# A change to a kernel

A Trainium2 kernel in raw Bass. Each change is traced through the code before it is run; then its result is given, and at the end why.

## The inputs

From the reference program:

~~~python
kernel_name = 'mk_adj_resnorm_d2_adj_r2_a6fed8'
_drawn_inputs = setup_inputs
def setup_inputs(seed: int=0):
    np.random.seed(seed)
    _w = jnp.asarray
    def _rec_inputs():
        import jax
        import jax.numpy as jnp
        _gk = jax.random.key(seed)
        x = -0.0005207 + 1.001 * jax.random.normal(jax.random.fold_in(_gk, 1), (4096, 128), jnp.float32)
        _a = jax.random.bernoulli(jax.random.fold_in(_gk, 2), 0.000976562, (4096, 4096))
        _a = jnp.logical_or(_a, jnp.swapaxes(_a, -1, -2))
        _a = jnp.logical_or(_a, jnp.eye(4096, dtype=bool))
        adj = _a.astype(jnp.int32)
        return (x, adj)
    x, adj = _rec_inputs()
    def _L0_gnn_setup():
        import jax, jax.numpy as jnp
        import numpy as np
        N = 4096
        D_IN = 128
        D_HID = 128
        D_OUT = 128
        key = jax.random.key(seed)
        k_x, k_a, k_q, k_k, k_v = jax.random.split(key, 5)
        X = jax.random.normal(k_x, (N, D_IN), dtype=jnp.float32)
        A = jax.random.randint(k_a, (N, N), 0, 2, dtype=jnp.int32)
        A = A * (1 - jnp.eye(N, dtype=jnp.int32))
        Wq = jax.random.normal(k_q, (D_IN, D_HID), dtype=jnp.float32) / 10.0
        Wk = jax.random.normal(k_k, (D_IN, D_HID), dtype=jnp.float32) / 10.0
        Wv = jax.random.normal(k_v, (D_IN, D_OUT), dtype=jnp.float32) / 10.0
        return {'X': X, 'A': A, 'Wq': Wq, 'Wk': Wk, 'Wv': Wv}
    _L0_gnn_all = _L0_gnn_setup()
    _L0_gnn_in = {k: v for k, v in _L0_gnn_all.items() if k in ('Wq', 'Wk', 'Wv')}
    del _L0_gnn_all
    def _L1_gnn_setup():
        import jax, jax.numpy as jnp
        import numpy as np
        N = 4096
        D_IN = 128
        D_OUT = 128
        NEG_INF = -9000000000000000.0
        key = jax.random.key(seed)
        k1, k2, k3, k4 = jax.random.split(key, 4)
        node_features = jax.random.normal(k1, (N, D_IN), dtype=jnp.float32)
        adjacency_matrix = jax.random.randint(k2, (N, N), 0, 2, dtype=jnp.int32)
        W = jax.random.normal(k3, (D_OUT, D_IN), dtype=jnp.float32) / np.sqrt(D_IN)
        b_W = jnp.zeros((D_OUT,), dtype=jnp.float32)
        a_vec = jax.random.normal(k4, (2 * D_OUT,), dtype=jnp.float32) / np.sqrt(2 * D_OUT)
        b_a = jnp.zeros((1,), dtype=jnp.float32)
        return {'node_features': node_features, 'adjacency_matrix': adjacency_matrix, 'W': W, 'b_W': b_W, 'a_vec': a_vec, 'b_a': b_a}
    _L1_gnn_all = _L1_gnn_setup()
    _L1_gnn_in = {k: v for k, v in _L1_gnn_all.items() if k in ('W', 'b_W', 'a_vec', 'b_a')}
    del _L1_gnn_all
    return {'x': x, 'adj': adj, 'L0_gnn_Wq': _L0_gnn_in['Wq'], 'L0_gnn_Wk': _L0_gnn_in['Wk'], 'L0_gnn_Wv': _L0_gnn_in['Wv'], 'L1_gnn_W': _L1_gnn_in['W'], 'L1_gnn_b_W': _L1_gnn_in['b_W'], 'L1_gnn_a_vec': _L1_gnn_in['a_vec'], 'L1_gnn_b_a': _L1_gnn_in['b_a']}
def setup_inputs(seed=0):
    import zlib
    import numpy as np
    out = dict(_drawn_inputs(seed))
    spreads = {'L1_gnn_b_W': (0.0, 0.1)}
    factors = {}
    for name, (base, spread) in spreads.items():
        noise = np.random.default_rng([zlib.crc32(name.encode()), seed]).standard_normal(out[name].shape)
        drawn = base * np.exp(spread * noise) if base else spread * noise
        out[name] = jnp.asarray(drawn.astype(out[name].dtype))
    for name, factor in factors.items():
        out[name] = (out[name] * factor).astype(out[name].dtype)
    return out
~~~

## The kernel

This version passes the check below. Parts that the changes do not touch are left out, as marked.

~~~python
from contextlib import ExitStack
import numpy as np
import concourse.bass as bass
from concourse import mybir
F32 = mybir.dt.float32
F16 = mybir.dt.float16
F8 = mybir.dt.float8e4
I32 = mybir.dt.int32
ALU = mybir.AluOpType
ACT = mybir.ActivationFunctionType
AX = mybir.AxisListType.X
P = 128
EPS = 1e-5
SLOPE = 0.2
MAX_EXP = 13.5
MAX_F = 1.7
# ... lines 17 to 24 stand in the diff
    T = N // P
    Q = 4
    QUADS = T // Q
    G = 4
    TG = T // G
    GW = TG * P
    HW = GW // 2
    U = 16
    S = G * U
    CW = 1024
    PW = 512
    CHUNKS = N // CW
    PARTS = 4
    LOADS = PARTS * CHUNKS * G
    SLOTS = 8
    NA = 3
# ... lines 41 to 60 stand in the diff
    ba_11 = b_a.rearrange("(a d) -> a d", a=1)
    with ExitStack() as ctx:
        def sb(name, shape, dt=F32):
            return ctx.enter_context(nc.sbuf_tensor(name, shape, dt))
        def sem(name):
            return ctx.enter_context(nc.semaphore(name))
        banks = ctx.enter_context(nc.psum_tensor("banks", [P, 8, 512], F32))
        bank = [banks[:, i, :] for i in range(8)]
        def wide(i):
            return banks[:, i:i + 2, :].rearrange("p b c -> p (b c)")
        def quad(i):
# ... lines 72 to 84 stand in the diff
        wv = sb("wv", [P, D])
        w_nat = sb("w_nat", [P, D])
        acol = sb("acol", [P, 2])
        bcol = sb("bcol", [P, 1])
        brow = sb("brow", [1, D])
        ba = sb("ba", [1, 1])
        u = sb("u", [P, 2])
        bb = sb("bb", [P, 2])
        cs = sb("cs", [P, 2])
# ... lines 94 to 103 left out
        xhat_st = sb("xhat_st", [P, T, D + 2])
        xhat, st_cols = xhat_st[:, :, 0:D], xhat_st[:, :, D:D + 2]
# ... lines 106 to 108 left out
        R = sb("R", [P, 2, GW])
# ... lines 110 to 117 left out
        centre_u = sb("centre_u", [P, D + 2])
        centre = centre_u[:, 0:D]
        m0_t = sb("m0_t", [P, D])
        m0c_um = sb("m0c_um", [P, D + 2])
        w_tc = sb("w_tc", [P, D])
        brow_c = sb("brow_c", [1, D])
# ... lines 124 to 142 stand in the diff
        frstd = sb("frstd", [P, 2, Q])
        diag = sb("diag", [P, T], I32)
        ext = sb("ext", [P, 4])
        checks = sb("checks", [P, T + 4])
        held = sb("held", [P, 1])
# ... lines 148 to 153 stand in the diff
        a_loaded = [sem(f"a_loaded{k}") for k in range(SLOTS)]
        consts_ready = sem("consts_ready")
        vec_const = sem("vec_const")
        pe_const = sem("pe_const")
        norm_ready = sem("norm_ready")
        xt_ready = sem("xt_ready")
        xt_copied = sem("xt_copied")
        y0_ready = sem("y0_ready")
        y0_kept = sem("y0_kept")
        bn_ready = sem("bn_ready")
        moments_ready = sem("moments_ready")
        rv_ready = sem("rv_ready")
        rstd_ready = sem("rstd_ready")
        xhat_ready = sem("xhat_ready")
        xhat_later = sem("xhat_later")
# ... lines 169 to 177 stand in the diff
        at_ready = sem("at_ready")
# ... lines 179 to 191 left out
        out_ready = sem("out_ready")
# ... lines 193 to 201 stand in the diff
            else:
                eng.wait_ge(xhat_later, i - 1)
        def group_at(slot, offset):
            g, rest = divmod(slot - offset, U)
            return g - 1 if rest == 0 and 1 <= g < G else None
        def quad_tiles(i):
            return slice(Q * i, Q * (i + 1))
        with nc.Block() as block:
            @block.sync
            def _(sp):
                def load_x(i):
                    sp.dma_start(x_sb[:, quad_tiles(i), :], x_t[:, i, :, :]).then_inc(x_loaded[i], 16)
                def load(m):
# ... lines 215 to 220 left out
                    sp.dma_start(a_parts[:, m % SLOTS, :, :],
                                 adj_t[:, 2 * g + h, :, col:col + PW]).then_inc(a_loaded[m % SLOTS], 16)
                def store(g, q):
                    if 2 * g + q < 2 * G - 1:
                        sp.wait_ge(out_ready, 2 * g + q + 1)
# ... lines 226 to 247 stand in the diff
                for m in range(SLOTS, LOADS):
# ... lines 249 to 256 left out
            def _(pool):
# ... lines 258 to 264 left out
                nc.gpsimd.affine_select(out=centre, in_=centre, compare_op=ALU.not_equal, fill=1.0 - 1.0 / D,
                                        base=0, pattern=[[-1, P]], channel_multiplier=1).then_inc(consts_ready, 1)
                nc.gpsimd.affine_select(out=last_row[:, :], in_=last_row[:, :], compare_op=ALU.not_equal, fill=-1.0,
                                        base=1 - P, pattern=[[0, P]], channel_multiplier=1).then_inc(consts_ready, 1)
                nc.gpsimd.memset(e_last[0:1, P - 1:P], 1.0).then_inc(consts_ready, 1)
# ... lines 270 to 282 stand in the diff
                    pool.wait_ge(rstd_ready, i + 1)
# ... lines 284 to 289 stand in the diff
                    pool.wait_ge(exps_ready, 3 * i + 1)
# ... lines 291 to 293 left out
                    nc.gpsimd.tensor_tensor(f[:, :, 0:D - 1], xhat[:, ts, 0:D - 1],
# ... lines 295 to 301 left out
                def finish(g, q):
# ... lines 303 to 316 left out
                    nc.gpsimd.tensor_tensor(out_sb[:, quad_tiles(q), :], y[:, quad_tiles(q), :],
                                            frstd[:, q, :].unsqueeze(2).broadcast_to([P, Q, D]),
                                            ALU.mult).then_inc(out_ready, 1)
                root(0)
# ... lines 321 to 330 stand in the diff
            @block.scalar
# ... lines 332 to 337 stand in the diff
                        act.wait_ge(y0_ready, i - 3)
                    nc.scalar.copy(x_tr[:, i % 4, :], ps_xt[i][:, :]).then_inc(xt_copied, 1)
                def keep(i):
                    act.wait_ge(y0_ready, i + 1)
# ... lines 342 to 350 stand in the diff
                                         scale=SLOPE - 1).then_inc(exps_ready, 1)
                    nc.scalar.activation(cr_exp[:, 1, ts], st_cols[:, ts, 0], ACT.Exp, bias=bias[:, 3:4],
                                         scale=1 - SLOPE).then_inc(exps_ready, 1)
                def rows(g, h, src):
# ... lines 355 to 362 stand in the diff
                    act.wait_ge(a_loaded[m % SLOTS], 16 * (m // SLOTS + 1))
                    if n >= 2:
# ... lines 365 to 371 stand in the diff
                        act.wait_ge(fin_mm, 2 * g)
                    nc.scalar.copy(acc_t[:, h * HW:(h + 1) * HW], ps_acc[g % 2][h][:, :]).then_inc(acc_copied, 1)
                def squares(g, q):
# ... lines 375 to 379 left out
                                                   accum_out=ss[:, q, r:r + 1])
# ... lines 381 to 408 stand in the diff
                    if (g := group_at(slot, ACC_AT)) is not None:
# ... lines 410 to 420 left out
                for k in range(2):
                    cols = slice(k * HW // 2, (k + 1) * HW // 2)
# ... lines 423 to 430 left out
                for r in range(2):
                    ins = nc.scalar.activation(out_sb[:, Q + r, :], y[:, Q + r, :], ACT.Copy,
                                               scale=frstd[:, 1, r:r + 1])
                ins.then_inc(out_scaled, 1)
            @block.vector
            def _(dve):
                done = [0]
                def step(ins, s=vec_const):
                    done[0] += 1
                    ins.then_inc(s, 1)
                    dve.wait_ge(s, done[0])
# ... lines 442 to 466 stand in the diff
                                            ALU.mult).then_inc(vec_const, 1)
                    nc.vector.tensor_scalar(bias[:, 1:2], norm_u[:, :], -0.5 * D ** 0.5, float(np.log(V_SCALE)),
                                            ALU.mult, ALU.add).then_inc(vec_const, 1)
                    done[0] += 2
                    step(nc.vector.scalar_tensor_tensor(out=bias[:, 2:3], in0=norm_u[:, :], scalar=D ** 0.5,
                                                        in1=cs[:, 0:1], op0=ALU.mult, op1=ALU.add))
                    nc.vector.tensor_scalar(bias[:, 3:4], bias[:, 2:3], 1 - SLOPE, None,
                                            ALU.mult).then_inc(vec_const, 1)
                    nc.vector.tensor_copy(w2c_den[:, D:D + 1], ident[:, P - 1:P]).then_inc(vec_const, 1)
                    done[0] += 2
                    assert done[0] == BIASES
                def weights2(n):
                    dve.wait_ge(pe_const, 6 + n)
                    if n == 0:
                        step(nc.vector.tensor_copy(w_tc[:, :], ps_w2[:, 0:D]))
                        step(nc.vector.tensor_copy(brow_c[:, :], ps_w2[0:1, D:2 * D]))
                        assert done[0] == ROWS_READY
# ... lines 484 to 540 stand in the diff
                    if b == 0:
                        dve.wait_ge(at_ready, s + 1)
# ... lines 543 to 553 stand in the diff
                    dve.wait_ge(fin_mm, 2 * g + q + 1)
                    nc.vector.reciprocal(rden[:, q, :], ps[:, :, D]).then_inc(rden_ready, 1)
                def residuals(g, q, ps, rs):
# ... lines 557 to 561 left out
                    for r in rs:
                        ins = nc.vector.scalar_tensor_tensor(out=y[:, Q * q + r, :], in0=ps[:, r, 0:D],
# ... lines 564 to 567 left out
                def variances(g, q):
                    n = 2 * g + q
# ... lines 570 to 597 stand in the diff
                                divisors(g, q, quad(2 * (g % 2)))
                            if b == 1 and (g := group_at(slot, at)) is not None:
                                residuals(g, q, quad(2 * (g % 2)), (0, 1))
                            if b == 0 and (g := group_at(slot, at + 1)) is not None:
# ... lines 602 to 644 left out
                nc.vector.tensor_scalar(frv[:, T - Q:T - 2], ss[:, 1, 0:2], 1.0 / D, EPS, ALU.mult,
                                        ALU.add).then_inc(frv_last, 1)
                dve.wait_ge(bn_ready, QUADS + 1)
                nc.vector.scalar_tensor_tensor(out=moments[:, 0, 2:4], in0=bn[:, 2:4, 2], scalar=D * EPS,
# ... lines 649 to 655 stand in the diff
                nc.vector.tensor_scalar(checks[:, 0:T], frv[:, :], FLT_MAX, None, ALU.is_le).then_inc(verdict, 1)
# ... lines 657 to 667 left out
                nc.vector.tensor_scalar(flag[:, :], ps_row[0:1, 0:1], total, None, ALU.not_equal).then_inc(verdict, 1)
                dve.wait_ge(verdict, 14)
            @block.tensor
            def _(pe):
# ... lines 672 to 682 stand in the diff
                    ins.then_inc(xt_ready, 1)
                def layer0(i):
                    pe.wait_ge(xt_copied, i + 1)
                    if i == 0:
                        pe.wait_ge(vec_const, M0_READY)
                    elif i == 2:
                        pe.wait_ge(xhat_ready, 1)
                    elif i > 2:
                        pe.wait_ge(y0_kept, i - 2)
                    for q in range(Q):
                        ins = nc.tensor.matmul(ps_y0[i][:, q, 0:D + 2], x_tr[:, i % 4, q * P:(q + 1) * P],
                                               m0c_um[:, :], start=True, stop=True)
# ... lines 695 to 705 stand in the diff
                        ins = nc.tensor.transpose(dst[:, q * P:(q + 1) * P],
# ... lines 707 to 728 stand in the diff
                    else:
                        pe.wait_ge(vec_const, ROWS_READY)
                        nc.tensor.matmul(ps_w2[:, 0:D], less_last[:, :], w_tc[:, :], start=True, stop=False)
                        nc.tensor.matmul(ps_w2[:, 0:D], e_last[:, :], brow_c[:, :], start=False,
                                         stop=True).then_inc(pe_const, 1)
                def turn(s):
# ... lines 735 to 745 stand in the diff
                        ins = nc.tensor.transpose(ps_at[s % NA][:, r * P:(r + 1) * P],
                                                  a16[:, n % 2, r, c // 2, :, c % 2], ident16[:, :])
                    ins.then_inc(at_ready, 1)
                def sums(s):
# ... lines 750 to 756 stand in the diff
                            pe.wait_ge(y_ready, 2 * (g - 1))
# ... lines 758 to 763 left out
                def products(s, b, h):
                    g, t = divmod(s, U)
                    k, j = 2 * s + b, 2 * t + b
                    cols = slice(h * HW, (h + 1) * HW)
# ... lines 768 to 802 left out
                x_turned(0)
                weights()
# ... lines 805 to 840 stand in the diff
                                 stop=True).then_inc(verdict_pe, 1)
# ... lines 842 to 878 left out
        with nc.Block() as block:
            @block.tensor
            def _(pe):
                with if_general(pe):
# ... lines 883 to 897 left out
                    def by_cols(w, bias_row):
                        for i in range(QUADS):
                            for q in range(Q):
                                t = Q * i + q
                                dst = bank[0][:, q * P:(q + 1) * P]
# ... lines 903 to 947 left out
                    def keep(dst):
                        kept[0] += 1
                        act.wait_ge(g_made, kept[0])
                        nc.scalar.copy(dst, bank[0][:, :]).then_inc(g_kept, 1)
# ... lines 952 to 1008 left out
                            def step(ins):
                                done[0] += 1
                                ins.then_inc(g_vec[n], 1)
                                dve.wait_ge(g_vec[n], ROWS[n] * t + done[0])
# ... lines 1013 to 1082 left out
~~~

## The check

Each version is built for the chip and then run in the instruction-level simulator with its race detector on. The run must end, and the outputs must be finite and agree with the reference within bounds. A version can fail by a data race, a semaphore race, a deadlock, NaN or inf, wrong values, a read of memory that it has not written, or a refusal by the build. The simulator fills memory that was never written with NaN and refuses most reads of bytes that still belong to an earlier tile.

## Change 1, to the kernel above

~~~diff
--- before.py
+++ after.py
@@ -17,8 +17,8 @@
 V_SCALE = 1024.0
 FLT_MAX = float(np.finfo(np.float32).max)
 NEG = 9e15
-ONE = 128.0
-HIGH_BITS = -8192
+CODE_SCALE, CODE_BIAS = 255.0, -254.0
+BELOW = 1 - 2.0 ** -11
 def graph_layers(nc, x, adj, Wq, Wk, Wv, W, b, a_vec, b_a, out, force_general=False):
     N, D = x.shape
     assert D == P and N == 4096
@@ -41,20 +41,19 @@
     NE = 8
     CONV_AHEAD = 6
     HALVED = 3
-    TURN, COPY, MULTIPLY, KEEP = -8, -7, -6, -5
-    STATS, VARY0, EXPS, PACK = -4, -3, -2, -1
+    FIRST = QUADS - 4
+    W2_AT, W2_KEPT_AT = (5, 8), (8, 11)
     SPREAD_AT, R_AT = (11, 13), (12, 14)
     ACC_AT, PROJECT_AT, FIN_AT, SQUARE_AT, VARY_AT = 4, 5, 8, 10, 12
     NEXT_HALF = 3
-    U_READY, BB_READY, M0_READY, CS_READY, BIASES = 4, 6, 8, 9, 14
+    U_READY, BB_READY, CENTRE_READY, CS_READY, M0_READY, BIASES = 4, 5, 7, 8, 9, 14
     ROWS_READY, W2_READY = 16, 17
     x_t = x.rearrange("(i p q) d -> p i q d", p=P, q=Q)
     out_t = out.rearrange("(i p q) d -> p i q d", p=P, q=Q)
     adj_t = adj.rearrange("(i p q) n -> p i q n", p=P, q=Q)
     x_nat = x.rearrange("(t p) d -> p t d", p=P)
     out_nat = out.rearrange("(t p) d -> p t d", p=P)
-    a1_col = a_vec[0:D].rearrange("(p c) -> p c", c=1)
-    a2_col = a_vec[D:2 * D].rearrange("(p c) -> p c", c=1)
+    a_cols = a_vec.rearrange("(c p) -> p c", p=D)
     b_col = b.rearrange("(p c) -> p c", c=1)
     b_row = b.rearrange("(a d) -> a d", a=1)
     diagonal = adj.rearrange("i j -> (i j)")[0:N * N:N + 1].rearrange("(t p) -> p t", p=P)
@@ -72,13 +71,14 @@
             return banks[:, i:i + 2, :].rearrange("p b (h c) -> p (b h) c", h=2)
         ps_acc = [[bank[0], bank[1]], [bank[2], bank[3]]]
         ps_y0 = [quad(2), quad(0)] + [quad(2)] * (QUADS - 2)
-        ps_xt = [bank[7], bank[4]] * 2 + [bank[7]] * (QUADS - 4)
+        ps_xt = [bank[7], bank[4], bank[6], bank[6]] + [bank[7]] * (QUADS - 4)
         ps_at = [bank[4 + i][:, :].bitcast(F16) for i in range(NA)]
         ps_code = [bank[4 + i][:, :].bitcast(F8).rearrange("p (n b) -> p n b", b=2) for i in range(NA)]
         ps_row = bank[7]
         ps_u = bank[5]
         ps_m0 = bank[6]
-        ps_w2 = bank[6]
+        ps_cs = bank[3]
+        ps_w2 = bank[7]
         ident = sb("ident", [P, P])
         ident16 = sb("ident16", [P, P], F16)
         ones = sb("ones", [P, P])
@@ -124,19 +124,19 @@
         w2c_den = sb("w2c_den", [P, D + 1])
         bn = sb("bn", [P, Q, 6])
         moments = sb("moments", [P, 2, Q])
+        mean_var = sb("mean_var", [P, 2, Q, 2])
         rv = sb("rv", [P, 2, Q])
         rstd = sb("rstd", [P, 2, Q])
         norm_u = sb("norm_u", [P, 1])
         bias = sb("bias", [P, 4])
         minus_half = sb("minus_half", [P, 1])
         half = sb("half", [P, 1])
+        code_bias = sb("code_bias", [P, 1])
         v_exp = sb("v_exp", [P, T])
         cr_exp = sb("cr_exp", [P, 2, T])
-        cr_high = sb("cr_high", [P, 2, T], I32)
         cr_word = sb("cr_word", [P, 2, T])
         cr_half = cr_word[:, :, :].rearrange("p k t -> p (k t)").bitcast(F16).rearrange(
             "p (k t h) -> p k t h", k=2, h=2)
-        c_word = sb("c_word", [P, T])
         rden = sb("rden", [P, 2, Q])
         ss = sb("ss", [P, 2, Q])
         frv = sb("frv", [P, T])
@@ -148,6 +148,7 @@
         w_loaded = sem("w_loaded")
         wv_loaded = sem("wv_loaded")
         avec_loaded = sem("avec_loaded")
+        bcol_loaded = sem("bcol_loaded")
         biases_loaded = sem("biases_loaded")
         diag_loaded = sem("diag_loaded")
         x_loaded = [sem(f"x_loaded{i}") for i in range(QUADS)]
@@ -169,9 +170,9 @@
         exps_ready = sem("exps_ready")
         feat_ready = sem("feat_ready")
         parts_ready = sem("parts_ready")
-        high_ready = sem("high_ready")
+        aggr_ready = sem("aggr_ready")
+        cols_ready = sem("cols_ready")
         words_ready = sem("words_ready")
-        c_ready = sem("c_ready")
         row_ready = sem("row_ready")
         r_ready = sem("r_ready")
         codes_ready = sem("codes_ready")
@@ -193,9 +194,6 @@
         stored = [sem(f"stored{q}") for q in range(2)]
         verdict = sem("verdict")
         verdict_pe = sem("verdict_pe")
-        def quad_at(slot, offset, first=2):
-            i, odd = divmod(slot - offset, 2)
-            return i if not odd and first <= i < QUADS else None
         def wait_xhat(eng, i):
             if i < 2:
                 eng.wait_ge(xhat_ready, i + 1)
@@ -226,22 +224,17 @@
                     else:
                         sp.wait_ge(out_scaled, 2)
                     sp.dma_start(out_t[:, 2 * g + q, :, :], out_sb[:, quad_tiles(q), :]).then_inc(stored[q], 16)
-                sp.dma_start(acol[:, 0:1], a1_col).then_inc(avec_loaded, 16)
-                sp.dma_start(acol[:, 1:2], a2_col).then_inc(avec_loaded, 16)
                 load_x(0)
+                sp.dma_start(acol[:, :], a_cols, allow_slow_non_contiguous=True).then_inc(avec_loaded, 16)
                 load_x(1)
                 load(0)
                 load(1)
-                for dst, src in ((bcol[:, :], b_col), (brow[:, :], b_row), (ba[:, :], ba_11)):
-                    sp.dma_start(dst, src).then_inc(biases_loaded, 16)
                 load_x(2)
                 load_x(3)
                 load(2)
-                load_x(4)
-                load_x(5)
                 load(3)
-                load_x(6)
-                load_x(7)
+                for i in range(4, QUADS):
+                    load_x(i)
                 for m in range(4, SLOTS):
                     load(m)
                 sp.dma_start(diag[:, :], diagonal, allow_slow_non_contiguous=True).then_inc(diag_loaded, 16)
@@ -270,13 +263,18 @@
                 nc.gpsimd.memset(ones[:, :], 1.0).then_inc(consts_ready, 1)
                 nc.gpsimd.memset(minus_half[:, :], -0.5).then_inc(consts_ready, 1)
                 nc.gpsimd.memset(half[:, :], 0.5).then_inc(consts_ready, 1)
+                nc.gpsimd.memset(code_bias[:, :], CODE_BIAS).then_inc(consts_ready, 1)
                 pool.wait_ge(consts_ready, 11)
                 pool.wait_ge(vec_const, CS_READY)
                 nc.gpsimd.tensor_tensor(norm_u[:, :], cs[:, 1:2], half[:, :], ALU.pow).then_inc(norm_ready, 1)
                 def root(i):
-                    pool.wait_ge(rv_ready, i + 1)
                     if i >= 2:
                         wait_xhat(pool, i - 2)
+                        pool.wait_ge(aggr_ready, i - 1)
+                        pool.wait_ge(rstd_ready, i - 1)
+                        nc.gpsimd.tensor_scalar(rv[:, i % 2, :], mean_var[:, i % 2, :, 1], EPS, None,
+                                                ALU.add).then_inc(rv_ready, 1)
+                    pool.wait_ge(rv_ready, i + 1)
                     nc.gpsimd.tensor_tensor(rstd[:, i % 2, :], rv[:, i % 2, :],
                                             minus_half[:, :].broadcast_to([P, Q]), ALU.pow).then_inc(rstd_ready, 1)
                 def divide(i):
@@ -284,6 +282,14 @@
                     nc.gpsimd.tensor_tensor(xhat_st[:, quad_tiles(i), :], xhat_st[:, quad_tiles(i), :],
                                             rstd[:, i % 2, :].unsqueeze(2).broadcast_to([P, Q, D + 2]),
                                             ALU.mult).then_inc(xhat_later, 1)
+                def words(i):
+                    ts = quad_tiles(i)
+                    pool.wait_ge(exps_ready, 3 * i + 3)
+                    nc.gpsimd.tensor_scalar(cr_half[:, :, ts, 1], cr_exp[:, :, ts], BELOW, None,
+                                            ALU.mult).then_inc(words_ready, 1)
+                    pool.wait_ge(words_ready, 2 * i + 1)
+                    nc.gpsimd.tensor_tensor(cr_half[:, :, ts, 0], cr_exp[:, :, ts], cr_half[:, :, ts, 1],
+                                            ALU.subtract).then_inc(words_ready, 1)
                 def features(i):
                     ts = quad_tiles(i)
                     f = feat[:, i % 2, :, :]
@@ -321,10 +327,15 @@
                 root(1)
                 features(0)
                 features(1)
-                for i in range(2, QUADS):
+                for i in (2, 3):
                     root(i)
                     divide(i)
+                for i in range(2, QUADS):
+                    words(i)
                     features(i)
+                    if i + 2 < QUADS:
+                        root(i + 2)
+                        divide(i + 2)
                 for g in range(G):
                     finish(g, 0)
                     finish(g, 1)
@@ -332,6 +343,9 @@
             def _(act):
                 act.dma_start(w_nat[:, :], W).then_inc(w_loaded, 16)
                 act.dma_start(wv[:, :], Wv).then_inc(wv_loaded, 16)
+                act.dma_start(bcol[:, :], b_col).then_inc(bcol_loaded, 16)
+                act.dma_start(ba[:, :], ba_11).then_inc(biases_loaded, 16)
+                act.dma_start(brow[:, :], b_row).then_inc(biases_loaded, 16)
                 def copy_xt(i):
                     act.wait_ge(xt_ready, i + 1)
                     if i >= 4:
@@ -342,9 +356,11 @@
                     nc.scalar.copy(xhat_st[:, quad_tiles(i), :], ps_y0[i][:, :, 0:D + 2]).then_inc(y0_kept, 1)
                 def exps(i):
                     ts = quad_tiles(i)
-                    wait_xhat(act, i)
-                    if i == 0:
+                    if i < 2:
+                        act.wait_ge(cols_ready, i + 1)
                         act.wait_ge(vec_const, BIASES)
+                    else:
+                        wait_xhat(act, i)
                     nc.scalar.activation(v_exp[:, ts], st_cols[:, ts, 1], ACT.Exp, bias=bias[:, 1:2],
                                          scale=1.0).then_inc(exps_ready, 1)
                     nc.scalar.activation(cr_exp[:, 0, ts], st_cols[:, ts, 1], ACT.Exp, bias=bias[:, 0:1],
@@ -355,8 +371,7 @@
                     act.wait_ge(row_ready, 2 * g + h + 1)
                     if g >= 2:
                         act.wait_ge(p_ready, 2 * U * (g - 1))
-                    nc.scalar.activation(R[:, g % 2, h * HW:(h + 1) * HW], src[:, :], ACT.Copy,
-                                         scale=1 / ONE).then_inc(r_ready, 1)
+                    nc.scalar.copy(R[:, g % 2, h * HW:(h + 1) * HW], src[:, :]).then_inc(r_ready, 1)
                 def codes(m):
                     n, part = divmod(m, PARTS)
                     k, h = divmod(part, 2)
@@ -365,7 +380,8 @@
                         act.wait_ge(at_ready, 4 * (n - 2) + 2 * (k + 1))
                     nc.scalar.activation(a8[:, n % 2, Q * h:Q * (h + 1), k * PW:(k + 1) * PW],
                                          a_parts[:, m % SLOTS, :, :],
-                                         ACT.Relu, scale=ONE, saturate=False).then_inc(codes_ready, 1)
+                                         ACT.Relu, bias=code_bias[:, :], scale=CODE_SCALE,
+                                         saturate=False).then_inc(codes_ready, 1)
                 def copy_acc(g, h):
                     act.wait_ge(mm_done, 2 * U * (g + 1))
                     if g >= 1:
@@ -381,28 +397,30 @@
                     ins.then_inc(ss_ready, 1)
                 copy_xt(0)
                 copy_xt(1)
+                act.wait_ge(consts_ready, 12)
                 codes(0)
                 codes(1)
                 exps(0)
+                copy_xt(2)
                 exps(1)
-                copy_xt(2)
+                rows(0, 0, ps_row)
+                rows(0, 1, ps_row)
                 copy_xt(3)
-                rows(0, 0, ps_acc[0][0])
-                rows(0, 1, ps_acc[0][1])
                 keep(2)
                 codes(2)
-                keep(3)
                 codes(3)
                 for slot in range(-2, S):
-                    if (i := quad_at(slot, COPY, 4)) is not None:
-                        copy_xt(i)
-                    if (i := quad_at(slot, KEEP, 4)) is not None:
+                    i = slot + 5
+                    if 3 <= i < QUADS:
                         keep(i)
-                    if (i := quad_at(slot, EXPS)) is not None:
+                    if 4 <= i + 1 < QUADS:
+                        copy_xt(i + 1)
+                    m = slot + CONV_AHEAD
+                    if m < LOADS:
+                        codes(m)
+                    i = slot + 4
+                    if 2 <= i < QUADS:
                         exps(i)
-                    m = slot + CONV_AHEAD
-                    if 4 <= m < LOADS:
-                        codes(m)
                     for h in range(2):
                         if slot % U == R_AT[h] and slot >= 0 and slot // U + 1 < G:
                             rows(slot // U + 1, h, ps_row)
@@ -442,25 +460,30 @@
                 dve.wait_ge(consts_ready, 11)
                 step(nc.vector.tensor_tensor(less_last[:, :], ident[:, :], last_row[:, :], ALU.add))
                 step(nc.vector.tensor_copy(ident16[:, :], ident[:, :]))
+                dve.wait_ge(avec_loaded, 16)
+                dve.wait_ge(bcol_loaded, 16)
+                nc.vector.scalar_tensor_tensor(out=bb[:, 0:1], in0=acol[:, 0:1], scalar=acol[:, 1:2], in1=bcol[:, :],
+                                               op0=ALU.add, op1=ALU.mult).then_inc(vec_const, 1)
+                done[0] += 1
                 dve.wait_ge(pe_const, 1)
                 step(nc.vector.tensor_copy(u[:, :], ps_u[:, 0:2]))
+                assert done[0] == U_READY
+                nc.vector.tensor_tensor(bb[:, 1:2], u[:, 1:2], u[:, 1:2], ALU.mult).then_inc(vec_const, 1)
+                done[0] += 1
+                assert done[0] == BB_READY
                 dve.wait_ge(pe_const, 2)
-                step(nc.vector.tensor_tensor(m0_t[:, :], ps_m0[:, 0:D], ident[:, :], ALU.add))
-                assert done[0] == U_READY
-                dve.wait_ge(biases_loaded, 16 * 3)
-                nc.vector.scalar_tensor_tensor(out=bb[:, 0:1], in0=acol[:, 0:1], scalar=acol[:, 1:2], in1=bcol[:, :],
-                                               op0=ALU.add, op1=ALU.mult).then_inc(vec_const, 1)
-                nc.vector.tensor_tensor(bb[:, 1:2], u[:, 1:2], u[:, 1:2], ALU.mult).then_inc(vec_const, 1)
+                nc.vector.tensor_tensor(m0_t[:, :], ps_m0[:, 0:D], ident[:, :], ALU.add).then_inc(vec_const, 1)
+                dve.wait_ge(pe_const, 3)
+                nc.vector.tensor_copy(centre_u[:, D:D + 2], ps_u[:, 2:4]).then_inc(vec_const, 1)
                 done[0] += 2
-                assert done[0] == BB_READY
-                dve.wait_ge(pe_const, 3)
-                step(nc.vector.tensor_copy(centre_u[:, D:D + 2], ps_u[:, 2:4]))
+                assert done[0] == CENTRE_READY
                 dve.wait_ge(pe_const, 4)
-                step(nc.vector.tensor_copy(m0c_um[:, :], ps_m0[:, 0:D + 2]))
+                nc.vector.tensor_copy(cs[:, :], ps_cs[:, 0:2]).then_inc(vec_const, 1)
+                dve.wait_ge(pe_const, 5)
+                nc.vector.tensor_copy(m0c_um[:, :], ps_m0[:, 0:D + 2]).then_inc(vec_const, 1)
+                done[0] += 2
+                dve.wait_ge(vec_const, done[0])
                 assert done[0] == M0_READY
-                dve.wait_ge(pe_const, 5)
-                step(nc.vector.tensor_copy(cs[:, :], ps_u[:, 0:2]))
-                assert done[0] == CS_READY
                 def biases():
                     dve.wait_ge(norm_ready, 1)
                     nc.vector.tensor_scalar(bias[:, 0:1], norm_u[:, :], (1 - SLOPE) * D ** 0.5, None,
@@ -484,57 +507,56 @@
                     else:
                         step(nc.vector.tensor_copy(w2c_den[:, 0:D], ps_w2[:, 0:D]))
                         assert done[0] == W2_READY
-                def y0(i):
-                    return ps_y0[i][:, :, 0:D + 2] if i < 2 else xhat_st[:, quad_tiles(i), :]
-                def stats(i, n):
+                def stats(i):
+                    dve.wait_ge(y0_ready, i + 1)
+                    if i == 1:
+                        dve.wait_ge(moments_ready, 2)
+                    for r in range(Q):
+                        ins = nc.vector.bn_stats(bn[:, r, :], ps_y0[i][:, r, 0:D])
+                    ins.then_inc(bn_ready, 1)
+                    dve.wait_ge(bn_ready, i + 1)
+                    if i == 1:
+                        dve.wait_ge(rv_ready, 1)
+                    nc.vector.scalar_tensor_tensor(out=moments[:, 0, :], in0=bn[:, :, 2], scalar=D * EPS,
+                                                   in1=bn[:, :, 5], op0=ALU.add, op1=ALU.add).then_inc(moments_ready, 1)
+                    nc.vector.scalar_tensor_tensor(out=moments[:, 1, :], in0=bn[:, :, 1], scalar=-1.0,
+                                                   in1=bn[:, :, 4], op0=ALU.mult, op1=ALU.mult).then_inc(moments_ready, 1)
+                    dve.wait_ge(moments_ready, 2 * i + 2)
+                    nc.vector.scalar_tensor_tensor(out=rv[:, i % 2, :], in0=moments[:, 0, :], scalar=1.0 / D,
+                                                   in1=moments[:, 1, :], op0=ALU.mult,
+                                                   op1=ALU.add).then_inc(rv_ready, 1)
+                def stats_later(i, n):
                     if n == 0:
-                        if i < 2:
-                            dve.wait_ge(y0_ready, i + 1)
-                        else:
-                            dve.wait_ge(y0_kept, i - 1)
-                        if i >= 1:
-                            dve.wait_ge(moments_ready, 2 * i)
+                        dve.wait_ge(y0_kept, i - 1)
+                        dve.wait_ge(moments_ready, 4)
+                        if i > 2:
+                            dve.wait_ge(aggr_ready, i - 2)
                         for r in range(Q):
-                            ins = nc.vector.bn_stats(bn[:, r, :], y0(i)[:, r, 0:D])
+                            ins = nc.vector.bn_stats(bn[:, r, :], xhat[:, Q * i + r, :])
                         ins.then_inc(bn_ready, 1)
-                    elif n == 1:
+                    else:
                         dve.wait_ge(bn_ready, i + 1)
-                        if i >= 1:
-                            dve.wait_ge(rv_ready, i)
-                        nc.vector.scalar_tensor_tensor(out=moments[:, 0, :], in0=bn[:, :, 2], scalar=D * EPS,
-                                                       in1=bn[:, :, 5], op0=ALU.add,
-                                                       op1=ALU.add).then_inc(moments_ready, 1)
-                        nc.vector.scalar_tensor_tensor(out=moments[:, 1, :], in0=bn[:, :, 1], scalar=-1.0,
-                                                       in1=bn[:, :, 4], op0=ALU.mult,
-                                                       op1=ALU.mult).then_inc(moments_ready, 1)
+                        if i >= 4:
+                            dve.wait_ge(rv_ready, i - 1)
+                        for r in range(Q):
+                            ins = nc.vector.bn_aggr(mean_var[:, i % 2, r, :], bn[:, r, :])
+                        ins.then_inc(aggr_ready, 1)
+                def divide(i, cols):
+                    ins = nc.vector.tensor_tensor(xhat_st[:, quad_tiles(i), cols], ps_y0[i][:, :, cols],
+                                                  rstd[:, i % 2, :].unsqueeze(2).broadcast_to(
+                                                      [P, Q, cols.stop - cols.start]), ALU.mult)
+                    if cols.start == D:
+                        ins.then_inc(cols_ready, 1)
                     else:
-                        dve.wait_ge(moments_ready, 2 * i + 2)
-                        if i >= 2:
-                            dve.wait_ge(rstd_ready, i - 1)
-                        nc.vector.scalar_tensor_tensor(out=rv[:, i % 2, :], in0=moments[:, 0, :], scalar=1.0 / D,
-                                                       in1=moments[:, 1, :], op0=ALU.mult,
-                                                       op1=ALU.add).then_inc(rv_ready, 1)
-                def divide(i):
-                    dve.wait_ge(rstd_ready, i + 1)
-                    nc.vector.tensor_tensor(xhat_st[:, quad_tiles(i), :], y0(i),
-                                            rstd[:, i % 2, :].unsqueeze(2).broadcast_to([P, Q, D + 2]),
-                                            ALU.mult).then_inc(xhat_ready, 1)
-                def words(i, n):
+                        ins.then_inc(xhat_ready, 1)
+                def words(i):
                     ts = quad_tiles(i)
-                    if n == 0:
-                        dve.wait_ge(exps_ready, 3 * i + 3)
-                        nc.vector.tensor_scalar(cr_high[:, :, ts], cr_exp[:, :, ts].bitcast(I32), HIGH_BITS, None,
-                                                ALU.bitwise_and).then_inc(high_ready, 1)
-                    elif n == 1:
-                        dve.wait_ge(high_ready, i + 1)
-                        high = cr_high[:, :, ts].bitcast(F32)
-                        nc.vector.tensor_copy(cr_half[:, :, ts, 1], high).then_inc(words_ready, 1)
-                        nc.vector.tensor_tensor(cr_half[:, :, ts, 0], cr_exp[:, :, ts], high,
-                                                ALU.subtract).then_inc(words_ready, 1)
-                    else:
-                        dve.wait_ge(words_ready, 2 * i + 2)
-                        nc.vector.tensor_scalar(c_word[:, ts], cr_word[:, 0, ts], 1 / ONE, None,
-                                                ALU.mult).then_inc(c_ready, 1)
+                    dve.wait_ge(exps_ready, 3 * i + 3)
+                    nc.vector.tensor_scalar(cr_half[:, :, ts, 1], cr_exp[:, :, ts], BELOW, None,
+                                            ALU.mult).then_inc(words_ready, 1)
+                    dve.wait_ge(words_ready, 2 * i + 1)
+                    nc.vector.tensor_tensor(cr_half[:, :, ts, 0], cr_exp[:, :, ts], cr_half[:, :, ts, 1],
+                                            ALU.subtract).then_inc(words_ready, 1)
                 def edges(s, b):
                     g, t = divmod(s, U)
                     k = 2 * s + b
@@ -543,11 +565,11 @@
                         if t == 0:
                             dve.wait_ge(r_ready, 2 * (g + 1))
                         if g == 0 and t % 2 == 0:
-                            dve.wait_ge(c_ready, t // 2 + 1)
+                            dve.wait_ge(words_ready, t + 2)
                     if k >= NE:
                         dve.wait_ge(mm_done, k - NE + 1)
                     nc.vector.scalar_tensor_tensor(out=e_sb[:, k % NE, :], in0=R[:, g % 2, :],
-                                                   scalar=c_word[:, 2 * t + b:2 * t + b + 1],
+                                                   scalar=cr_word[:, 0, 2 * t + b:2 * t + b + 1],
                                                    in1=ps_code[s % NA][:, :, b], op0=ALU.max,
                                                    op1=ALU.mult).then_inc(p_ready, 1)
                 def divisors(g, q, ps):
@@ -570,28 +592,24 @@
                     dve.wait_ge(ss_ready, n + 1)
                     nc.vector.tensor_scalar(frv[:, Q * n:Q * (n + 1)], ss[:, q, :], 1.0 / D, EPS, ALU.mult,
                                             ALU.add).then_inc(frv_ready, 1)
-                for i in range(2):
-                    for n in range(3):
-                        stats(i, n)
-                    if i == 0:
-                        biases()
-                divide(0)
-                divide(1)
-                for i in range(2):
-                    for n in range(3):
-                        words(i, n)
-                weights2(0)
-                weights2(1)
+                scores, inner = slice(D, D + 2), slice(0, D)
+                biases()
+                stats(0)
+                stats(1)
+                dve.wait_ge(rstd_ready, 1)
+                divide(0, scores)
+                divide(0, inner)
+                dve.wait_ge(rstd_ready, 2)
+                divide(1, scores)
+                words(0)
+                words(1)
+                divide(1, inner)
                 for slot in range(S):
                     for b in range(2):
-                        if (i := quad_at(slot, STATS)) is not None:
-                            stats(i, b)
-                        if b == 0 and (i := quad_at(slot, VARY0)) is not None:
-                            stats(i, 2)
-                        if (i := quad_at(slot, PACK)) is not None:
-                            words(i, b)
-                        if b == 0 and (i := quad_at(slot, PACK + 1)) is not None:
-                            words(i, 2)
+                        if 2 <= slot + 1 < QUADS:
+                            stats_later(slot + 1, b)
+                        if b == 0 and slot in W2_KEPT_AT:
+                            weights2(W2_KEPT_AT.index(slot))
                         for q in range(2):
                             at = FIN_AT + NEXT_HALF * q
                             if b == 0 and (g := group_at(slot, at)) is not None:
@@ -649,7 +667,7 @@
                                                in1=bn[:, 2:4, 5], op0=ALU.add, op1=ALU.add).then_inc(moments_ready, 1)
                 nc.vector.scalar_tensor_tensor(out=moments[:, 1, 2:4], in0=bn[:, 2:4, 1], scalar=-1.0,
                                                in1=bn[:, 2:4, 4], op0=ALU.mult, op1=ALU.mult).then_inc(moments_ready, 1)
-                dve.wait_ge(moments_ready, 2 * QUADS + 2)
+                dve.wait_ge(moments_ready, 2 * 2 + 2)
                 nc.vector.scalar_tensor_tensor(out=frv[:, T - 2:T], in0=moments[:, 0, 2:4], scalar=1.0 / D,
                                                in1=moments[:, 1, 2:4], op0=ALU.mult, op1=ALU.add).then_inc(frv_last, 1)
                 dve.wait_ge(frv_last, 2)
@@ -672,11 +690,11 @@
                 pe.wait_ge(consts_ready, 11)
                 def x_turned(i):
                     pe.wait_ge(x_loaded[i], 16)
-                    if i == 2 or i == 3:
-                        pe.wait_ge(xt_copied, i - 1)
+                    if i == 1:
+                        pe.wait_ge(vec_const, CS_READY)
                     elif i == 4:
-                        pe.wait_ge(xt_copied, 3)
-                    elif i > 4:
+                        pe.wait_ge(r_ready, 2)
+                    elif i >= 2:
                         pe.wait_ge(xt_copied, i)
                     for q in range(Q):
                         ins = nc.tensor.transpose(ps_xt[i][:, q * P:(q + 1) * P], x_sb[:, Q * i + q, :], ident[:, :])
@@ -695,11 +713,9 @@
                     ins.then_inc(y0_ready, 1)
                 def spread(g, h, dst):
                     pe.wait_ge(words_ready, 2 * (2 * g + h + 1))
-                    if g == 0:
-                        pe.wait_ge(xhat_ready, 2)
-                    elif g == 1 and h == 0:
-                        pe.wait_ge(xt_copied, QUADS)
-                    else:
+                    if g == 1 and h == 0:
+                        pe.wait_ge(vec_const, W2_READY)
+                    elif g > 0 or h > 0:
                         pe.wait_ge(r_ready, 2 * g + h)
                     for q in range(Q):
                         t = TG * g + Q * h + q
@@ -707,22 +723,24 @@
                                                   cr_word[:, 1, t:t + 1].broadcast_to([P, P]), ident[:, :])
                     ins.then_inc(row_ready, 1)
                 def weights():
-                    pe.wait_ge(avec_loaded, 16 * 2)
+                    pe.wait_ge(avec_loaded, 16)
                     pe.wait_ge(w_loaded, 16)
                     nc.tensor.matmul(ps_u[:, 0:2], w_nat[:, :], acol[:, :], start=True, stop=True).then_inc(pe_const, 1)
                     pe.wait_ge(wv_loaded, 16)
                     nc.tensor.transpose(ps_m0[:, 0:D], wv[:, :], ident[:, :]).then_inc(pe_const, 1)
                     pe.wait_ge(vec_const, U_READY)
                     nc.tensor.matmul(ps_u[:, 2:4], centre, u[:, :], start=True, stop=True).then_inc(pe_const, 1)
-                    pe.wait_ge(vec_const, BB_READY + 1)
+                    pe.wait_ge(vec_const, BB_READY)
+                    pe.wait_ge(biases_loaded, 16 * 2)
+                    nc.tensor.matmul(ps_cs[:, 0:2], ones[:, :], bb[:, :], start=True, stop=False, skip_group_check=True)
+                    nc.tensor.matmul(ps_cs[:, 0:1], ones[0:1, :], ba[:, :], start=False, stop=True,
+                                     skip_group_check=True).then_inc(pe_const, 1)
+                    pe.wait_ge(vec_const, CENTRE_READY)
                     nc.tensor.matmul(ps_m0[:, 0:D + 2], m0_t[:, :], centre_u[:, :], start=True,
                                      stop=True).then_inc(pe_const, 1)
-                    nc.tensor.matmul(ps_u[:, 0:2], ones[:, :], bb[:, :], start=True, stop=False, skip_group_check=True)
-                    nc.tensor.matmul(ps_u[:, 0:1], ones[0:1, :], ba[:, :], start=False, stop=True,
-                                     skip_group_check=True).then_inc(pe_const, 1)
                 def weights2(n):
                     if n == 0:
-                        pe.wait_ge(vec_const, M0_READY)
+                        pe.wait_ge(xt_copied, QUADS)
                         nc.tensor.matmul(ps_w2[:, 0:D], w_nat[:, :], centre, start=True, stop=True)
                         nc.tensor.matmul(ps_w2[0:1, D:2 * D], bcol[:, :], centre, start=True,
                                          stop=True).then_inc(pe_const, 1)
@@ -735,11 +753,8 @@
                     n, c = divmod(s, 4)
                     if c % 2 == 0:
                         pe.wait_ge(codes_ready, PARTS * n + c + 2)
-                    if s == 0:
-                        pe.wait_ge(vec_const, BIASES)
+                    if s == 2:
                         pe.wait_ge(xt_copied, 4)
-                    if s == 2:
-                        pe.wait_ge(vec_const, W2_READY)
                     if s >= NA:
                         pe.wait_ge(p_ready, 2 * (s - NA + 1))
                     for r in range(TG):
@@ -750,7 +765,7 @@
                     g, t = divmod(s, U)
                     if t == 0:
                         if g == 0:
-                            pe.wait_ge(r_ready, 2)
+                            pe.wait_ge(xhat_ready, 2)
                         elif g == 1:
                             pe.wait_ge(y0_kept, QUADS - 2)
                         else:
@@ -805,36 +820,34 @@
                 x_turned(1)
                 layer0(0)
                 layer0(1)
-                weights2(0)
                 x_turned(2)
-                x_turned(3)
-                spread(0, 0, ps_acc[0][0])
-                spread(0, 1, ps_acc[0][1])
-                weights2(1)
-                layer0(2)
                 turn(0)
                 turn(1)
-                layer0(3)
+                spread(0, 0, ps_row)
+                spread(0, 1, ps_row)
+                x_turned(3)
+                layer0(2)
                 for slot in range(S):
-                    if (i := quad_at(slot, TURN, 4)) is not None:
-                        x_turned(i)
-                    if (i := quad_at(slot, MULTIPLY, 4)) is not None:
-                        layer0(i)
+                    if slot in W2_AT:
+                        weights2(W2_AT.index(slot))
                     for h in range(2):
                         if slot % U == SPREAD_AT[h] and slot // U + 1 < G:
                             spread(slot // U + 1, h, ps_row)
                     for q in range(2):
                         if (g := group_at(slot, PROJECT_AT + NEXT_HALF * q)) is not None:
                             project(g, q, quad(2 * (g % 2)))
-                    if 1 < slot < S - NA:
+                    if FIRST < slot < S - NA:
                         turn(slot + NA)
                     if slot < S - HALVED:
                         sums(slot)
-                    if slot == 0:
-                        turn(2)
-                    elif slot == 1:
-                        turn(3)
-                        turn(4)
+                    if slot + 3 < QUADS:
+                        layer0(slot + 3)
+                    if slot + 4 < QUADS:
+                        x_turned(slot + 4)
+                    if slot <= FIRST:
+                        turn(slot + 2)
+                    if slot == FIRST:
+                        turn(slot + 3)
                 last_sums()
                 pe.wait_ge(verdict, 13)
                 nc.tensor.matmul(ps_row[0:1, 0:1], held[:, :], ones[:, 0:1], start=True,
~~~

### Trace

1. Hunks in order.
- Constants: `CODE_SCALE`, `CODE_BIAS`, `BELOW` replace `ONE`, `HIGH_BITS`. New slot constants and `vec_const` thresholds.
- `a_cols` replaces two column views. `ps_xt` becomes banks 7, 4, 6, 6, then 7. `ps_cs` is bank 3, `ps_w2` bank 7.
- `mean_var` and `code_bias` appear. `cr_high` and `c_word` go.
- Semaphores `bcol_loaded`, `aggr_ready`, `cols_ready` are added. `high_ready`, `c_ready` go.
- SP: one `acol` DMA, and the bias loads move to ACT.
- Pool: `code_bias`, `rv` for quads 2 to 7, and `words` for quads 2 to 7.
- ACT: codes with a bias, `rows` as a copy, a new order.
- DVE: reordered constants, split `divide`, `stats_later`, `edges` reading `cr_word`.
- PE: reordered weights, turns, layers and spreads.

2. Do the `vec_const` numbers agree? `less_last` 1, `ident16` 2, `bb[:, 0:1]` 3, `u` 4 (U_READY), `bb[:, 1:2]` 5 (BB_READY), `m0_t` 6, `centre_u` 7 (CENTRE_READY), `cs` 8, `m0c_um` 9. `biases` makes 10, 11, 12, 13, 14. `weights2` makes 15, 16, 17. All asserts hold. `pe_const` runs u 1, transpose 2, centre 3, cs 4, m0 5, w2 6 and 7, as DVE waits for them.

3. New loads. `acol` is one DMA, waited at 16 by both DVE and PE. `ba` and `brow` share `biases_loaded`, and PE waits for the full 32. `bcol` has its own semaphore; PE's later read in `weights2` follows `vec_const` values that DVE raised after `bcol_loaded` 16. No partial count is used.

4. `code_bias` is increment 12. Readers waiting for 11 use only tensors ahead of it. ACT has `act.wait_ge(consts_ready, 12)` before `codes(0)`.

5. Do codes keep their meaning? 255·1−254 = 1 and 255·0−254 is clipped to 0; both are exact in fp32 and fp8. The 1/128 factors disappear from both `R` and the column word, so `max(R, c) * code` gives the same packed bits. Other adjacency values do not arise from these inputs.

6. Is the new split ordered correctly under max? For x in [1, 2) the fp16 spacing is 2^-10. x·(1−2^-11) lies at least half a spacing below x, so rounding to nearest cannot exceed x. At x = 1 the high part is 1−2^-11 and the low part is 2^-11. The low half is never negative, and equal high halves compare by a monotone low half. The residual is under about 1.5 spacings, which fp16 holds well.

7. Banks at the start. PE writes cs in bank 3; DVE's copy is increment 8, and `layer0(0)` in banks 2 and 3 waits for 9. DVE reads bank 6 for `m0_t` while PE uses banks 5 and 3; the second bank 6 write waits for 7. `x_turned(2)` takes bank 6 after `layer0(0)` has waited for M0_READY, and `x_turned(3)` waits for `xt_copied` 3. `turn(0)` in bank 4 follows the `xt_copied` 2 wait. `turn(2)` in bank 6 waits for `xt_copied` 4. None of these overlap.

8. Bank 7 holds xt(0), both first spreads, xt(4 to 7), then `ps_w2`. `spread(0, 0)` waits for `words_ready` 2, which descends from `exps(0)`, later on ACT than `copy_xt(0)`; ACT is strict FIFO. `spread(0, 1)` waits for `r_ready` 1, `x_turned(4)` for 2, `weights2(0)` for `xt_copied` 8, and `spread(1, 0)` for W2_READY 17. The chain is closed.

9. Split divide. `divide(0, scores)` raises `cols_ready`, `divide(0, inner)` raises `xhat_ready`. `layer0(2)` over banks 2 and 3 waits for `xhat_ready` 1, and the strict FIFO of VectorE puts scores earlier. The first sums in banks 0 and 1 wait for `xhat_ready` 2, after `divide(1, inner)`. `exps(0)` and `exps(1)` need only the score columns and wait for `cols_ready`.

10. Can `words_ready`, raised by DVE and then Pool, be met by the wrong increment? DVE makes 1 to 4. Pool's first needs `exps_ready` 9. ACT's `exps(2)` follows `rows(0, 1)`, which waits for `row_ready` 2, and PE's second spread waited for `words_ready` 4. So the fifth increment follows all four. `edges` waits t+2: 2 at t=0, 6 at t=4, 16 at t=14, matching quad t/2.

11. `rv_ready` likewise: `root(1)` waited for 2 before `root(2)` raises 3. `root(2)` rewrites `rv[:, 0]` after `rstd_ready` 1, and `rstd[:, 0]` after `xhat_ready` 1. `root(4)` uses `xhat_later` 1, `aggr_ready` 3, `rstd_ready` 3.

12. `stats_later(2)` waits for `y0_kept` 1 and `moments_ready` 4; `stats_later(4)` rewrites `bn` after `aggr_ready` 2 and `mean_var[:, 0]` after `rv_ready` 3. Pool's in-place divide follows `aggr_ready`, so DVE has finished reading xhat. At the end `bn_ready` is 2+6+1 = 9 and `moments_ready` is 4+2 = 6, both as waited. The aggregated variance equals the old centred formula.

13. Deadlock, first trips. PE slot 0: sums(0) needs edges(0), which needs turn(0), `r_ready` 2 and words 2, all produced before the loops. PE then makes `layer0(3)`, `x_turned(4)` and turn(2). ACT slot −2 does keep(3), copy_xt(4), codes(4), then exps(2), which needs Pool's divide(2) and DVE slot 1; DVE slot 1 needs turn(1) and keep(2). Pool takes root(3) before words(2), needing DVE slot 2, whose edges need turn(2) and words 4.

14. Middle trips. DVE slot 4 needs words 6, from exps(2). PE slot 4's turn(6) needs `codes_ready` 8, from ACT slot 1, behind exps(4), which needs DVE slot 3. ACT slot 2's exps(6) needs DVE slot 5, served by turn(5) from PE slot 3. ACT slot 3 issues codes(9) ahead of exps(7), and exps(7) needs DVE slot 6, served by turn(6). PE slot 5 needs copy_xt(7), ACT slot 1.

15. Late constants. PE slot 8 waits for ROWS_READY, made at the head of DVE slot 8 from PE's slot 5 product. DVE reaches it with turns up to 7. PE slot 11 waits for 17, from DVE slot 11 and PE slot 8. Turns: slots 0 to 4 give 2 to 6, slot 4 also 7, slot 5 gives 8, slot 60 gives 63; none is missed.

16. Lines 291 to 293 and 295 to 301 with feature waits, and parts of `sums`, are left out. The operands of Pool's `tensor_scalar` and `tensor_tensor` are all in SBUF, so the PSUM ban is not touched. The Trainium skill does not say whether the builder objects to any Pool dtype mix here.

17. Weighing: no fault found. The riskiest new access is Pool's `words(2)` sharing `words_ready` with DVE; `pe.wait_ge(words_ready, 2 * (2 * g + h + 1))` in `spread`, through `rows` and `exps(2)`, closes it. The forecast is a pass, with residual risk in unseen lines and the long cross-engine chain.

Verdict before the run: it passes the check (chance of passing: 82 in 100).

### Result

The version passed the check. It also gave the right result on a Trainium2 chip.

## Why change 1 passed

A near version deadlocked:

~~~text
DeadlockException: Deadlock detected!
simulate(): machine quiescent with 12 timeline(s) still parked — deadlock:
  The program has branches, so an instruction said to be still to come may never run.
  Core 0: DVE is stuck at I-1335 (TensorScalarPtr, kernel.py:671): moments_ready (Sem131) is 6 and must be >= 18. Everything found on this core that adds to it has run; DVE I-1333 (TensorScalarPtr, kernel.py:668) is the last in program order.
  Core 0: PE is stuck at I-3072 (Matmult, kernel.py:853): verdict (Sem162) is 11 and must be >= 13. DVE I-1337 (TensorScalarPtr, kernel.py:674) would add 1, but comes 1 instruction after I-1335, where DVE is stuck; 2 more instructions would add to it.
[cut]
~~~

From that version to this one:

~~~diff
--- before.py
+++ after.py
@@ -668,5 +668,5 @@
                 nc.vector.scalar_tensor_tensor(out=moments[:, 1, 2:4], in0=bn[:, 2:4, 1], scalar=-1.0,
                                                in1=bn[:, 2:4, 4], op0=ALU.mult, op1=ALU.mult).then_inc(moments_ready, 1)
-                dve.wait_ge(moments_ready, 2 * QUADS + 2)
+                dve.wait_ge(moments_ready, 2 * 2 + 2)
                 nc.vector.scalar_tensor_tensor(out=frv[:, T - 2:T], in0=moments[:, 0, 2:4], scalar=1.0 / D,
                                                in1=moments[:, 1, 2:4], op0=ALU.mult, op1=ALU.add).then_inc(frv_last, 1)
~~~

The easiest place to break was the tail of the vector stream. In the earlier kernel every quad raised `moments_ready` twice, so the tail waited for `2 * QUADS + 2`, which is 18. After the change only `stats(0)` and `stats(1)` raise it, giving 4. Quads 2 to 7 go through `stats_later`, whose `bn_aggr` raises `aggr_ready` instead. The two tail instructions bring the total to 6.

The line that keeps it right is `dve.wait_ge(moments_ready, 2 * 2 + 2)`. The near version differs only there. Its message says DVE is stuck at I-1335 with `moments_ready` at 6 against 18, everything found on that core that adds to it having run. PE then waits for `verdict` 13 at 11, because I-1337, which would add 1, stands behind I-1335.

The neighbouring wait `dve.wait_ge(bn_ready, QUADS + 1)` rightly stays: `stats` raises `bn_ready` twice, `stats_later` six times, and one increment for the tail makes 9.

The deciding rule, read from the code and confirmed by the message, is that a wait threshold must not exceed the sum of all the increments that can reach the semaphore, those already made and those still to come.

The trace in hindsight. The forecast was right. Step 12 decided it: it counted `moments_ready` as 4+2 = 6 and `bn_ready` as 2+6+1 = 9, and both recount correctly. Steps 13 and 16 rest partly on left-out lines, namely parts of `sums` and the waits in `features`. The pass settles, for the checker, the doubt in step 16 about the operands of Pool's `words`, and the long chain across engines in steps 13 to 15. The chip run, reported separately, gave the right result.

To carry over. When some loop trips move to a path that raises another semaphore, recount every later threshold on the old semaphore, the tail's included, against the increments that remain.
